# A change to a kernel

A Trainium2 kernel in raw Bass for eight cores. Each change is traced through the code before it is run; then its result is given, and at the end why.

## The inputs

From the reference program:

~~~python
kernel_name = 'mk_recurrent_d1_jaxref_1024_0486b5'
def setup_inputs(seed: int = 0):
    np.random.seed(seed)
    _w = jnp.asarray
    def _L0_attn_setup():
        import jax, jax.numpy as jnp
        import numpy as np
        NUM_HEADS = 16
        USE_MASKING = True
        NEG_INF = -1000000000.0
        key = jax.random.key(seed)
        k1, k2 = jax.random.split(key)
        B, S, D = (2, 2048, 1024)
        x = jax.random.normal(k1, (B, S, D), dtype=jnp.float32)
        qkv_weights = jax.random.normal(k2, (D, 3 * D), dtype=jnp.float32) * (1.0 / np.sqrt(D))
        return {'x': x, 'qkv_weights': qkv_weights}
    _L0_attn_in = _L0_attn_setup()
    def _L0_ffn_setup():
        import jax, jax.numpy as jnp
        import numpy as np
        B, S, IN, OUT = (4, 8192, 1024, 1024)
        EPS = 1e-06
        def _xla_quantized_matmul(x2d, weight_q, weight_scale):
            amax = jnp.max(jnp.abs(x2d), axis=-1, keepdims=True)
            x_scale = jnp.maximum(amax, EPS) / 127.0
            x_q = jnp.clip(jnp.round(x2d / x_scale), -128, 127).astype(jnp.int8)
            acc = jax.lax.dot_general(x_q, weight_q, (((1,), (1,)), ((), ())), preferred_element_type=jnp.int32)
            return acc.astype(jnp.float32) * x_scale * weight_scale[None, :]
        key = jax.random.key(seed)
        k1, k2, k3, k4 = jax.random.split(key, 4)
        x = jax.random.normal(k1, (B, S, IN), dtype=jnp.float32)
        weight_q = jax.random.randint(k2, (OUT, IN), -128, 128, dtype=jnp.int32).astype(jnp.int8)
        weight_scale = jax.random.uniform(k3, (OUT,), dtype=jnp.float32, minval=0.001, maxval=0.01)
        bias = jax.random.normal(k4, (OUT,), dtype=jnp.float32) * 0.01
        return {'x': x, 'weight_q': weight_q, 'weight_scale': weight_scale, 'bias': bias}
    _L0_ffn_in = _L0_ffn_setup()
    _d = {
        "L0_attn_x": _L0_attn_in["x"],
        "L0_attn_qkv_weights": _L0_attn_in["qkv_weights"],
        "L0_ffn_weight_q": _L0_ffn_in["weight_q"],
        "L0_ffn_weight_scale": _L0_ffn_in["weight_scale"],
        "L0_ffn_bias": _L0_ffn_in["bias"],
    }
    _x0 = _d["L0_attn_x"]
    _d["L0_attn_x"] = jax.random.normal(jax.random.fold_in(jax.random.key(seed), 1), (4, 4096, 1024), dtype=_x0.dtype)
    del _x0
    return _d
~~~

## The kernel

This version passes the check below. Parts that the changes do not touch are left out, as marked.

~~~python
import numpy as np
import ml_dtypes
import concourse.bass as bass
import concourse.mybir as mybir
from contextlib import ExitStack
from concourse.bass_utils import run_bass_kernel_spmd
F32 = mybir.dt.float32
BF16 = mybir.dt.bfloat16
I8 = mybir.dt.int8
AF = mybir.ActivationFunctionType
ALU = mybir.AluOpType
AX = mybir.AxisListType
# ... lines 13 to 36 stand in the diff
        self.place = {}
# ... lines 38 to 54 stand in the diff
        return (n - 4) % self.NT
    def residuals(self):
        seq, self.added = [], []
        for e in self.seq:
            seq.append(e)
            if e == self.begun:
                seq.extend((("res", 0), ("res", 1)))
            if e[0] in ("gt", "out"):
                self.added.append(e)
                seq.append(("res", len(self.added) + 1))
        self.seq = [e for e in seq if e[0] != "res" or e[1] < len(self.added)]
# ... lines 66 to 73 stand in the diff
                add(("tr", i + 1))
            add(("kk", i))
            if i + 3 < NT:
                add(("norm", i + 3))
            if i + NX < NT:
                add(("load", i + NX))
            if i >= 1:
                add(("scat", i - 1))
            if i + 4 < NT:
                add(("stats", i + 4))
            for at, kind in ((6, "wv"), (11, "wq"), (16, "w8"), (20, "cst")):
                if i == at:
                    add((kind,))
        add(("scat", NT - 1))
    def fillers(self):
        NT, NC, NU = self.NT, self.NC, len(self.units)
        at = {x: n for n, x in enumerate(self.units)}
# ... lines 91 to 116 stand in the diff
        later = []
        gated = set()
        outs = []
        now = {"u": -1, "ffn": -1}
        def later_upto(upto):
            for item in sorted(it for it in later if it[0] <= upto):
                if item not in later:
                    continue
                later.remove(item)
                kind, n = item[1]
                if kind == "th":
                    seq.append(("th", n))
                    later.append((now["u"] + 2, ("gate", n)))
                elif kind == "pq":
                    seq.append(item[1])
                    later.append((now["u"] + 2, ("xtq", n)))
                elif kind == "xtq":
                    pass
                elif kind != "gate":
                    seq.append(item[1])
                elif n >= 4:
                    seq.append(("gt", n))
                else:
                    seq.append(("gm", n))
                    gated.add(n)
                    flush()
        def all_later(kinds):
            while any(it[1][0] in kinds for it in later):
                later_upto(min(it[0] for it in later if it[1][0] in kinds))
        def flush():
            while outs and len(gated) == 4:
                seq.append(("out", outs.pop(0)))
        def prepare(n):
            if n + 1 < NT:
                later.append((now["u"] + 1, ("pl", n + 1)))
            if n < NT:
                for ahead, kind in ((1, "pn"), (3, "pm"), (5, "pq")):
                    later.append((now["u"] + ahead, (kind, n)))
        def begin(g):
            groups.remove(g)
            e = g["e"]
            if e[0] == "xt":
# ... lines 159 to 174 stand in the diff
            return 2.0 if e[0] == "xt" else 1.0
        def pace(u):
            most = 0.0
            w = sum(weight(e) for e in open_group)
            r, v = 0.0, u
            for g in groups:
                while v < g["by"] and v < NU:
                    r += room[v]
                    v += 1
                w += g["w"]
                most = max(most, w / max(r, 0.5))
            return most
        def may(g, u):
            if g["e"][0] in ("xt", "f"):
                first = next(h for h in groups if h["e"][0] in ("xt", "f"))
                if first is not g or g["e"][0] == "xt" and any(
                        it[1][0] == "pq" or it[1][0] == "xtq" for it in later):
                    return False
            return g["after"] < u
        def demand(e):
            while e not in have:
                if open_group:
                    step()
# ... lines 198 to 229 stand in the diff
                    if g is None:
                        credit = min(credit, 2.0)
                        break
                    if g["e"][0] == "f" and seq[-1] == ("xt", g["e"][1]):
                        credit = min(credit, 4.0)
                        break
                    begin(g)
                if credit < weight(open_group[0]):
                    break
                credit -= weight(open_group[0])
                step()
        while groups or open_group:
            if not open_group:
                begin(groups[0])
            step()
        all_later(("th", "gate"))
        while pend:
            av(pend.pop(0))
def build_program(S=4096):
    NT = S // 128
    NC = S // TC
# ... lines 251 to 258 stand in the diff
    wq_h = nc.dram_tensor("wq", [D, DL], F32, kind="ExternalInput").ap()
    wk_h = nc.dram_tensor("wk", [D, DL], F32, kind="ExternalInput").ap()
    wv_h = nc.dram_tensor("wv", [D, DL], F32, kind="ExternalInput").ap()
    w8_h = nc.dram_tensor("w8", [D, DL], I8, kind="ExternalInput").ap()
    wsc_h = nc.dram_tensor("wsc", [DL], F32, kind="ExternalInput").ap()
    bia_h = nc.dram_tensor("bia", [DL], F32, kind="ExternalInput").ap()
    idb_h = nc.dram_tensor("idb", [128, 128], BF16, kind="ExternalInput").ap()
    out_h = nc.dram_tensor("out", [S, DL], F32, kind="ExternalOutput").ap()
    stack = ExitStack()
    def sb(name, shape, dt, st=stack):
        return st.enter_context(nc.sbuf_tensor(name, shape, dt))
    def ps(name, shape, dt):
# ... lines 271 to 277 stand in the diff
    Wq = sb("Wq", [128, 8, DL], BF16)
    w8s = sb("w8s", [128, 8, DL], BF16)
    idb = sb("idb_s", [128, 128], BF16)
    nhalf = sb("nhalf", [128, 1], F32)
    mv = sb("mv", [128, NT, 2], F32)
    bnst = sb("bnst", [128, 2, 12], F32)
# ... lines 284 to 299 stand in the diff
    wkst = [w[:].rearrange("p k f -> p (k f)").bitcast(F32).rearrange("p (k f) -> p k f", f=DL)
            for w in (Wq, w8s)]
    eT = [sb(f"eT{i}", [128, 1024], BF16) for i in range(NE)]
    x2 = [sb(f"x2_{i}", [128, D], F32) for i in range(2)]
# ... lines 304 to 319 stand in the diff
    s_cst, s_id, s_st = sem("const_in"), sem("ident_in"), sem("out_at")
# ... lines 321 to 326 stand in the diff
    s_xn = [sem("act_xn"), sem("pool_xnb")]
    s_tr, s_xT, s_k, s_sca = sem("pe_tr"), sem("act_xnT"), sem("pe_k"), sem("dve_scatter")
    s_pn, s_pmx, s_pq1, s_pq = sem("pool_xn"), sem("dve_max"), sem("dve_quant1"), sem("dve_quant")
# ... lines 330 to 346 stand in the diff
    def sync_program(s):
        for e in plan.seq:
            if e[0] == "wk":
                for j in range(4):
                    s.dma_start(out=staged(j), in_=wk_h[256 * j:256 * j + 256, :].rearrange(
                        "(kk p) f -> p kk f", p=128)).then_inc(s_wk[j], 16)
            elif e[0] == "load":
                i = e[1]
# ... lines 355 to 357 left out
            elif e[0] == "pl":
                n, i = e[1], plan.token(e[1])
                if n < 2:
                    s.wait_ge(s_k, NT)
                else:
                    s.wait_ge(s_pq, n - 1)
                s.dma_start(out=x2[n % 2][:], in_=x_h[128 * i:128 * i + 128, :]).then_inc(s_x2[n % 2], 16)
            elif e[0] == "res":
                m = e[1]
                src, n = plan.added[m]
                if m >= 2:
                    s.wait_ge(s_res, m - 1)
                if src == "gt":
                    i = plan.token(n)
# ... lines 372 to 384 stand in the diff
    def pool_program(g):
        g.memset(nhalf[:], -0.5).then_inc(s_half, 1)
        for e in plan.seq:
            if e[0] == "wv":
                g.dma_start(**weights(Wv, wv_h)).then_inc(s_wv, 16)
            elif e[0] == "cast":
                for j in (1, 3):
                    g.wait_ge(s_wk[j], 16)
                    g.tensor_copy(Wk[:, 2 * j:2 * j + 2, :], staged(j)).then_inc(s_wkc[1], 1)
            elif e[0] == "wq":
                for h in (0, 1):
                    g.wait_ge(s_wkc[h], 2)
                g.dma_start(**weights(Wq, wq_h)).then_inc(s_wq, 16)
            elif e[0] == "w8":
                g.dma_start(**weights(w8s, w8_h)).then_inc(s_w8, 16)
            elif e[0] == "stats":
# ... lines 401 to 403 left out
                g.tensor_scalar_add(vpe[:, b:b + 1], mv[:, i, 1:2], EPS_LN).then_inc(s_vpe, 1)
# ... lines 405 to 409 left out
                g.tensor_scalar(nmr[:, i:i + 1], mv[:, i, 0:1], rstd[:, i:i + 1], -1.0,
                                ALU.mult, ALU.mult).then_inc(s_nmr, 1)
            elif e[0] == "norm" and e[1] % 2 == 1:
                i = e[1]
                if i >= 3:
                    g.wait_ge(s_tr, i - 2)
                g.wait_ge(s_nmr, i + 1)
                g.tensor_scalar(xnb[i % 3][:], xst[i % NX][:], rstd[:, i:i + 1], nmr[:, i:i + 1],
                                ALU.mult, ALU.add).then_inc(s_xn[1], 1)
            elif e[0] == "pn":
                n, i = e[1], plan.token(e[1])
# ... lines 421 to 433 stand in the diff
            elif e[0] in ("gt", "out"):
                m = plan.added.index(e)
                if e[0] == "gt":
# ... lines 437 to 444 stand in the diff
                g.tensor_tensor(a, a, r, ALU.add).then_inc(s_res, 1)
    def vector_program(v):
        v.memset(v_aug[:, :, :, 64:65], 2.0).then_inc(s_ones, 1)
        for e in plan.seq:
            if e[0] == "stats":
                i = e[1]
                b = i % 2
                v.wait_ge(s_x[i % NX], 16 * (i // NX + 1))
                for h in (0, 1):
                    v.bn_stats(bnst[:, b, 6 * h:6 * h + 6],
                               xst[i % NX][:, 512 * h:512 * h + 512]).then_inc(s_bn, 1)
                v.wait_ge(s_bn, 2 * i + 2)
# ... lines 457 to 466 stand in the diff
                v.wait_ge(s_pn, n + 1)
                v.reduce_max(amx[:, col], x2[n % 2][:], AX.X, apply_absolute_value=True).then_inc(s_pmx, 1)
                v.wait_ge(s_pmx, 4 * n + 1)
                v.tensor_scalar_max(amx[:, col], amx[:, col], EPS_Q).then_inc(s_pmx, 1)
                v.wait_ge(s_pmx, 4 * n + 2)
                v.tensor_scalar_mul(xsc[:, col], amx[:, col], INV127)
                v.reciprocal(qinv[:, col], amx[:, col]).then_inc(s_pmx, 1)
                v.wait_ge(s_pmx, 4 * n + 3)
                v.tensor_scalar_mul(qinv[:, col], qinv[:, col], 127.0).then_inc(s_pmx, 1)
            elif e[0] == "pq":
                n = e[1]
                v.wait_ge(s_pmx, 4 * n + 4)
                v.tensor_scalar(x2[n % 2][:], x2[n % 2][:], qinv[:, n:n + 1], MAGIC,
                                ALU.mult, ALU.add).then_inc(s_pq1, 1)
                v.wait_ge(s_pq1, n + 1)
                if n >= 1:
                    v.wait_ge(s_bank, plan.bank("xt", n - 1) + 1)
                v.tensor_scalar_sub(xqb[:], x2[n % 2][:], MAGIC).then_inc(s_pq, 1)
# ... lines 485 to 509 stand in the diff
                c, j = i // 4, i % 4
# ... lines 511 to 517 stand in the diff
                v.wait_ge(s_th, n + 1)
                v.scalar_tensor_tensor(gB[:, n, :], th[:], 1.0, z1[:],
# ... lines 520 to 539 stand in the diff
        a.dma_start(out=idb[:], in_=idb_h).then_inc(s_id, 16)
        for e in plan.seq:
            if e[0] == "cast":
                for j in (0, 2):
                    a.wait_ge(s_wk[j], 16)
                    a.activation(Wk[:, 2 * j:2 * j + 2, :], staged(j), AF.Copy).then_inc(s_wkc[0], 1)
            elif e[0] == "cst":
                a.dma_start(out=wscB[:], in_=wsc_h.partition_broadcast(128)).then_inc(s_cst, 16)
                a.dma_start(out=biaB[:], in_=bia_h.partition_broadcast(128)).then_inc(s_cst, 16)
            elif e[0] == "norm" and e[1] % 2 == 0:
                i = e[1]
                if i >= 3:
                    a.wait_ge(s_tr, i - 2)
                a.wait_ge(s_nmr, i + 1)
                a.activation(xnb[i % 3][:], xst[i % NX][:], AF.Identity, bias=nmr[:, i:i + 1],
                             scale=rstd[:, i:i + 1]).then_inc(s_xn[0], 1)
            elif e[0] == "tr":
                i = e[1]
# ... lines 558 to 564 stand in the diff
                a.wait_ge(s_z, i + 1)
# ... lines 566 to 587 stand in the diff
                    t.wait_ge(s_xT, i - 1)
                t.wait_ge(s_xn[i % 2], i // 2 + 1)
                for k in range(8):
                    ins = t.transpose(pv[:, 128 * k:128 * k + 128],
                                      xnb[i % 3][:, 128 * k:128 * k + 128], idb[:])
                ins.then_inc(s_tr, 1)
            elif e[0] == "kk":
# ... lines 595 to 598 left out
                        t.wait_ge(s_wkc[h], 2)
                if i >= 4:
                    t.wait_ge(s_sca, i - 3)
                t.wait_ge(s_xT, i + 1)
                for m in (0, 1):
                    for k in range(8):
                        for h in (0, 1):
# ... lines 606 to 674 stand in the diff
                    t.wait_ge(s_exp, u + 1)
# ... lines 676 to 693 stand in the diff
    with nc.Block() as block:
        @block.sync
        def _(s):
            sync_program(s)
        @block.gpsimd
        def _(g):
            pool_program(g)
# ... lines 701 to 712 left out
def _get_nc(S):
    if S not in _NC_CACHE:
        _NC_CACHE[S] = build_program(S)
    return _NC_CACHE[S]
def kernel(L0_attn_x, L0_attn_qkv_weights, L0_ffn_weight_q, L0_ffn_weight_scale,
           L0_ffn_bias):
    x = np.asarray(L0_attn_x)
    W = np.asarray(L0_attn_qkv_weights)
    w8 = np.asarray(L0_ffn_weight_q)
    wsc = np.asarray(L0_ffn_weight_scale)
    bia = np.asarray(L0_ffn_bias)
    B, S, D_ = x.shape
    assert D_ == D
    ident_b = np.eye(128, dtype=ml_dtypes.bfloat16)
    nc = _get_nc(S)
    in_maps = []
    for c in range(8):
        b, half = c // 2, c % 2
        hs = DL * half
        in_maps.append({
# ... lines 733 to 739 stand in the diff
            "bia": np.ascontiguousarray(bia[hs:hs + DL]),
            "idb": ident_b,
        })
    res = run_bass_kernel_spmd(nc, in_maps, core_ids=list(range(8)))
    out = np.empty((B, S, D), dtype=np.float32)
    for c in range(8):
        b, half = c // 2, c % 2
        out[b][:, DL * half:DL * half + DL] = np.asarray(res.results[c]["out"])
    return out
~~~

## The check

Each version is built for the chip and then run in the instruction-level simulator with its race detector on. The run must end, and the outputs must be finite and agree with the reference within bounds. A version can fail by a data race, a semaphore race, a deadlock, NaN or inf, wrong values, a read of memory that it has not written, or a refusal by the build. The simulator fills memory that was never written with NaN and refuses most reads of bytes that still belong to an earlier tile.

## Change 1, to the kernel above

~~~diff
--- before.py
+++ after.py
@@ -13,24 +13,26 @@
 D = 1024
 DL = 512
 NPAIR = 4
+NH = 8
 TC = 512
 EPS_LN = 1e-5
 EPS_Q = 1e-6
 INV127 = 1.0 / 127.0
 MAGIC = 12582912.0
-NE = 9
+NE = 6
+NQ = 5
 NX = 6
 FFN = (0, 0, 1, 3, 5, 7, 8, 8)
-LAG, HOLD = 3, 4
+LAG, HOLD = 3, 1
 class Plan:
     def __init__(self, NT, NC):
         self.NT, self.NC = NT, NC
         self.seq = []
-        self.units = [(c, P, jb) for c in range(NC) for P in range(NPAIR) for jb in range(4 * c + 4)]
-        self.group = {(c, P): n for n, (c, P) in enumerate((c, P) for c in range(NC) for P in range(NPAIR))}
+        self.units = [(c, h, w) for c in range(NC) for h in range(NH) for w in range(2 * c + 2)]
+        self.group = {(c, h): n for n, (c, h) in enumerate((c, h) for c in range(NC) for h in range(NH))}
         self.ends = {}
-        for u, (c, P, jb) in enumerate(self.units):
-            self.ends[c, P] = u
+        for u, (c, h, w) in enumerate(self.units):
+            self.ends[c, h] = u
         self.first_part()
         self.second_part()
         self.residuals()
@@ -38,17 +40,31 @@
         count = {}
         for e in self.seq:
             kind = e[0]
-            if kind in ("q", "f", "v") and e[-1] < 7:
+            if kind in ("q", "f", "v") and e[-2:] != (1, 7):
                 continue
-            key = e[:-1] if kind in ("q", "f", "v") else e
+            key = e[:-2] if kind in ("q", "f", "v") else e
             for name in (kind,) + (("bank",) if kind in ("q", "f", "v", "xt") else ()) + (
-                    ("gate",) if kind in ("gt", "gm", "out") else ()):
+                    ("gate",) if kind in ("gt", "gm", "out") else ()) + (
+                    ("nth",) if kind in ("q", "f", "v") else ()):
                 self.place[name, key] = count.get(name, 0)
+            if kind == "xt":
+                self.place["turned", key] = count.get("nth", 0) % 2
                 count[name] = count.get(name, 0) + 1
     def at(self, *key):
         return self.place[key[0], key]
     def bank(self, *key):
         return self.place["bank", key]
+    def pieces(self, u):
+        c, h, w = self.units[u]
+        if w < 2 * c:
+            return ((2 * w, 0, 0), (2 * w + 1, 0, 512))
+        if w == 2 * c:
+            return ((4 * c, 0, 0), (4 * c + 3, 384, 128))
+        return ((4 * c + 1, 128, 0), (4 * c + 2, 256, 256))
+    def nth(self, *key):
+        return self.place["nth", key]
+    def turned(self, n):
+        return self.place["turned", ("xt", n)]
     def gate(self, *key):
         return self.place["gate", key]
     def token(self, n):
@@ -66,8 +82,8 @@
     def first_part(self):
         NT, add = self.NT, self.seq.append
         for e in (("load", 0), ("load", 1), ("wk",), ("load", 2), ("load", 3), ("load", 4), ("load", 5),
-                  ("stats", 0), ("stats", 1), ("cast",), ("norm", 0), ("norm", 1), ("stats", 2),
-                  ("stats", 3), ("norm", 2), ("tr", 0)):
+                  ("stats", 0), ("norm", 0), ("cast",), ("stats", 1), ("norm", 1), ("tr", 0), ("stats", 2),
+                  ("stats", 3), ("norm", 2)):
             add(e)
         for i in range(NT):
             if i + 1 < NT:
@@ -91,26 +107,24 @@
         groups = []
         for c in range(NC):
             for f in range(NPAIR):
-                by = at[c, f, 0] - 2
-                if f:
-                    by = min(by, at[c, 0, 4 * c + 3])
-                groups.append({"e": ("q", c, f), "w": 8.0, "by": by, "after": self.ends[c - 1, f] if c else -1})
+                by = min(at[c, 2 * f, 0] - 5, at[c, 0, 2 * c + 1] if f else NU)
+                before = NPAIR * c + f - NQ
+                after = self.ends[before // NPAIR, 2 * (before % NPAIR) + 1] if before >= 0 else -1
+                groups.append({"e": ("q", c, f), "w": 16.0, "by": by, "after": after})
             for j in range(4):
-                groups.append({"e": ("v", 4 * c + j), "w": 8.0, "by": at[c, 0, 4 * c + j], "after": -1})
-        dues = [at[c, 0, 0] + 4 * (4 * c + 4) * (j + 1) // FFN[c] - 4 for c in range(NC) for j in range(FFN[c])]
+                by = at[c, 0, 2 * c + (j in (1, 2))]
+                groups.append({"e": ("v", 4 * c + j), "w": 16.0, "by": by, "after": -1})
+        dues = [at[c, 0, 0] + NH * (2 * c + 2) * (j + 1) // FFN[c] - 4 for c in range(NC) for j in range(FFN[c])]
         for n, by in enumerate(dues):
-            after = self.ends[self.token(n) // 4, NPAIR - 1] + LAG if n >= 4 else -1
+            after = self.ends[self.token(n) // 4, NH - 1] + LAG if n >= 4 else -1
             groups.append({"e": ("xt", n), "w": 2.0, "by": by - 6, "after": -1})
-            groups.append({"e": ("f", n), "w": 8.0, "by": by, "after": after})
+            groups.append({"e": ("f", n), "w": 16.0, "by": by, "after": after})
         groups.sort(key=lambda g: g["by"])
         return groups
     def second_part(self):
         NT, NC, units, seq = self.NT, self.NC, self.units, self.seq
         NU = len(units)
-        room = []
-        for c, P, jb in units:
-            jj = jb - 4 * c
-            room.append((1.0, 0.5, 0.0, 0.0)[jj] if jj > 0 else 1.0)
+        room = [1.0 if w < 2 * c else 0.6 for c, h, w in units]
         groups = self.fillers()
         have = set()
         open_group = []
@@ -159,16 +173,16 @@
                 all_later(("pl", "pn", "pm", "pq"))
                 open_group.append(e)
             else:
-                open_group.extend(e + (k,) for k in range(8))
+                open_group.extend(e + (half, k) for half in (0, 1) for k in range(8))
         def step():
             e = open_group.pop(0)
-            if e[0] == "f" and e[2] == 7:
+            if e[0] == "f" and e[2:] == (0, 7):
                 all_later(("th", "gate"))
             seq.append(e)
             if e[0] == "xt":
                 prepare(e[1] + 1)
-            elif e[-1] == 7:
-                have.add(e[:-1])
+            elif e[-2:] == (1, 7):
+                have.add(e[:-2])
                 if e[0] == "f":
                     later.append((now["u"] + 4, ("th", e[1])))
         def weight(e):
@@ -198,32 +212,31 @@
                 else:
                     begin(next(g for g in groups if g["e"] == e))
         def av(u):
-            c, P, jb = units[u]
-            if P == 0:
-                demand(("v", jb))
+            c, h, w = units[u]
+            if h == 0:
+                for jb, o, base in self.pieces(u):
+                    demand(("v", jb))
             seq.append(("av", u))
-            if jb == 4 * c + 3:
-                seq.append(("no", self.group[c, P]))
-                if c == NC - 1:
-                    outs.append(self.group[c, P])
+            if w == 2 * c + 1:
+                seq.append(("no", self.group[c, h]))
+                if c == NC - 1 and h % 2:
+                    outs.append(h // 2)
                     flush()
         seq.append(("pl", 0))
         self.begun = seq[-1]
         prepare(0)
         pend = []
         credit = 0.0
-        for u in range(0, NU, 2):
-            c, P, jb = units[u]
-            now["u"] = u + 1
-            demand(("q", c, P))
-            for v in (u, u + 1):
-                seq.append(("sc", v))
-                pend.append(v)
-            if not any(units[v][2] == 4 * units[v][0] + 3 for v in pend[:-2]):
-                later_upto(u + 1)
+        for u, (c, h, w) in enumerate(units):
+            now["u"] = u
+            demand(("q", c, h // 2))
+            seq.append(("sc", u))
+            pend.append(u)
+            if not any(units[v][2] == 2 * units[v][0] + 1 for v in pend[:-1]):
+                later_upto(u)
             while len(pend) > LAG and not (units[pend[0]][2] == 0 and len(pend) <= LAG + HOLD):
                 av(pend.pop(0))
-            credit += (room[u] + room[u + 1]) * pace(u)
+            credit += room[u] * pace(u)
             while credit > 0.0:
                 if not open_group:
                     g = next((g for g in groups if may(g, u)), None)
@@ -251,8 +264,7 @@
     G = S // 64
     plan = Plan(NT, NC)
     units = plan.units
-    NG = len(plan.group)
-    chunk_pair = {n: cp for cp, n in plan.group.items()}
+    chunk_head = {n: ch for ch, n in plan.group.items()}
     nc = bass.Bass("TRN2", target_bir_lowering=False)
     x_h = nc.dram_tensor("x", [S, D], F32, kind="ExternalInput").ap()
     xr_h = nc.dram_tensor("xr", [S, DL], F32, kind="ExternalInput").ap()
@@ -271,7 +283,7 @@
         return stack.enter_context(nc.psum_tensor(name, shape, dt))
     def sem(name):
         return stack.enter_context(nc.semaphore(name))
-    kT = sb("kT", [128, NPAIR, S], BF16)
+    kT = sb("kT", [128, 4 * G, 64], BF16)
     v_aug = sb("v_aug", [128, NT, 8, 65], BF16)
     xnT = sb("xnT", [128, NC, 8, TC], BF16)
     Wv = sb("Wv", [128, 8, DL], BF16)
@@ -284,16 +296,14 @@
     vpe = sb("vpe", [128, 2], F32)
     rstd = sb("rstd", [128, NT], F32)
     nmr = sb("nmr", [128, NT], F32)
-    amx = sb("amx", [128, NT], F32)
-    qinv = sb("qinv", [128, NT], F32)
+    amx, qinv = mv[:, :, 0], mv[:, :, 1]
     xsc = sb("xsc", [128, NT], F32)
-    linv = sb("linv", [128, 2, 4], F32)
+    linv = [sb(f"linv{i}", [128, 4], F32) for i in range(2)]
     wscB = sb("wscB", [128, DL], F32)
     biaB = sb("biaB", [128, DL], F32)
-    qT = sb("qT", [128, NPAIR, TC], BF16)
+    qT = sb("qT", [128, 2, NQ, TC], BF16)
     first = ExitStack()
     Wk = sb("Wk", [128, 8, DL], BF16, first)
-    Wkv = Wk[:].rearrange("p k (q h d) -> p k q h d", q=NPAIR, h=2)
     xst = [sb(f"xst{i}", [128, D], F32, first) for i in range(NX)]
     xnb = [sb(f"xnb{i}", [128, D], BF16, first) for i in range(3)]
     first.close()
@@ -304,16 +314,16 @@
     xqb = sb("xqb", [128, D], BF16)
     xqT = [sb(f"xqT{i}", [128, 8, 128], BF16) for i in range(2)]
     gB = sb("gB", [128, 4, DL], BF16)
+    oS = [sb(f"oS{i}", [128, 4, 65], F32) for i in range(2)]
     z1 = sb("z1", [128, DL], F32)
     th = sb("th", [128, DL], F32)
     xres = [sb(f"xres{i}", [128, 512], F32) for i in range(2)]
     att = [xnT[:, c, :, :].rearrange("p k n -> p (k n)").bitcast(F32).rearrange(
         "p (t n) -> p t n", t=4) for c in range(NC)]
     sT = [ps(f"sT{i}", [128, 1024], F32) for i in range(2)]
-    O = ps("O", [128, 1024], F32)
-    pm = [ps(f"pm{i}", [128, 512], F32) for i in range(2)]
-    Ov = O[:].rearrange("p (h x) -> p h x", h=2)[:, :, 0:260].rearrange(
-        "p h (t e) -> p h t e", e=65)
+    O = ps("O", [128, 2, 512], F32)
+    pm = ps("pm", [128, 2, 512], F32)
+    pmb = pm[:].bitcast(BF16)
     s_wk = [sem(f"wk_in{j}") for j in range(4)]
     s_wv, s_wq, s_w8 = (sem(n) for n in ("wv_in", "wq_in", "w8_in"))
     s_wkc = [sem("act_wk"), sem("pool_wk")]
@@ -321,6 +331,7 @@
     s_x = [sem(f"x_in{i}") for i in range(NX)]
     s_x2 = [sem(f"x2_in{i}") for i in range(2)]
     s_xr = [sem(f"xr_in{i}") for i in range(2)]
+    s_qsw = [sem(f"q_swapped{i}") for i in range(NQ)]
     s_half, s_ones = sem("pool_nhalf"), sem("dve_ones")
     s_bn, s_agg = sem("dve_bnstats"), sem("dve_aggr")
     s_vpe, s_rst, s_nmr = sem("pool_vpe"), sem("pool_rstd"), sem("pool_nmr")
@@ -330,17 +341,19 @@
     s_bank, s_free = sem("pe_bank"), sem("dve_bank")
     s_z, s_th, s_gt1, s_gate = sem("pool_z"), sem("act_tanh"), sem("dve_gate1"), sem("dve_gate")
     s_sc, s_exp, s_msk, s_av = sem("pe_scores"), sem("act_exp"), sem("pool_mask"), sem("pe_av")
-    s_li, s_O, s_res = sem("dve_linv"), sem("dve_O"), sem("pool_out")
+    s_O, s_li, s_att, s_res = sem("dve_O"), sem("dve_linv"), sem("dve_att"), sem("pool_out")
+    s_half1 = sem("pe_half")
     def weights(dst, src):
         return dict(out=dst[:], in_=src.rearrange("(kk p) f -> p kk f", p=128))
     def rows(h, c, P):
         return h[TC * c:TC * c + TC, 128 * P:128 * P + 128].rearrange("(t p) d -> p t d", p=128)
-    def diagonal(u):
-        c, P, jb = units[u]
-        return jb - 4 * c
+    def qplace(c, f):
+        return (NPAIR * c + f) % NQ, (NPAIR * c + f) // NQ
+    def columns(b):
+        return slice(256 * (b % 2), 256 * (b % 2) + 256)
     masked = {}
-    for u in range(len(units)):
-        if diagonal(u) >= 0:
+    for u, (c, h, w) in enumerate(units):
+        if w >= 2 * c:
             masked[u] = len(masked)
     def staged(j):
         return wkst[j // 2][:, 2 * (j % 2):2 * (j % 2) + 2, :]
@@ -372,13 +385,19 @@
                     s.dma_start(out=xres[m % 2][:], in_=xr_h[128 * i:128 * i + 128, :]).then_inc(s_xr[m % 2], 16)
                 else:
                     s.dma_start(out=xres[m % 2][:].rearrange("p (t d) -> p t d", t=4),
-                                in_=rows(xr_h, *chunk_pair[n])).then_inc(s_xr[m % 2], 16)
+                                in_=rows(xr_h, NC - 1, n)).then_inc(s_xr[m % 2], 16)
+            elif e[0] == "q" and e[-2:] == (1, 7):
+                c, f = e[1:3]
+                p, n = qplace(c, f)
+                s.wait_ge(s_free, plan.bank("q", c, f) + 1)
+                for r in (0, 64):
+                    s.dma_start(out=qT[64 - r:128 - r, 1, p, :], in_=qT[r:r + 64, 0, p, :]).then_inc(s_qsw[p], 16)
             elif e[0] == "gt":
                 i = plan.token(e[1])
                 s.wait_ge(s_res, plan.added.index(e) + 1)
                 s.dma_start(out=out_h[128 * i:128 * i + 128, :], in_=att[i // 4][:, i % 4, :]).then_inc(s_st, 16)
             elif e[0] == "out":
-                c, P = chunk_pair[e[1]]
+                c, P = NC - 1, e[1]
                 s.wait_ge(s_res, plan.added.index(e) + 1)
                 s.dma_start(out=rows(out_h, c, P), in_=att[c][:, :, 128 * P:128 * P + 128]).then_inc(s_st, 16)
         s.wait_ge(s_st, 16 * NT)
@@ -421,13 +440,15 @@
                 g.wait_ge(s_x2[n % 2], 16 * (n // 2 + 1))
                 g.tensor_scalar(x2[n % 2][:], x2[n % 2][:], rstd[:, i:i + 1], nmr[:, i:i + 1],
                                 ALU.mult, ALU.add).then_inc(s_pn, 1)
-            elif e[0] == "f" and e[2] == 7:
+            elif e[0] == "f" and e[2:] == (1, 7):
                 g.wait_ge(s_free, plan.bank("f", e[1]) + 1)
                 g.tensor_tensor(z1[:], z1[:], biaB[:], ALU.add).then_inc(s_z, 1)
             elif e[0] == "sc" and e[1] in masked:
                 u = e[1]
-                o = 128 * diagonal(u)
-                dg = eT[u % NE][:].rearrange("p (b n) -> p b n", b=2)[:, :, o:o + 128]
+                (jb, o, base), (jb2, o2, base2) = plan.pieces(u)
+                apart = base2 + o2 - base - o
+                dg = eT[u % NE][:, base + o:base + o + 2 * apart].rearrange(
+                    "p (b n) -> p b n", b=2)[:, :, 0:128]
                 g.wait_ge(s_exp, u + 1)
                 g.affine_select(dg, dg, [[0, 2], [1, 128]], ALU.is_ge, 0.0, base=0,
                                 channel_multiplier=-1).then_inc(s_msk, 1)
@@ -437,8 +458,7 @@
                     i = plan.token(e[1])
                     a, r = att[i // 4][:, i % 4, :], xres[m % 2][:]
                 else:
-                    c, P = chunk_pair[e[1]]
-                    a = att[c][:, :, 128 * P:128 * P + 128]
+                    a = att[NC - 1][:, :, 128 * e[1]:128 * e[1] + 128]
                     r = xres[m % 2][:].rearrange("p (t d) -> p t d", t=4)
                 g.wait_ge(s_xr[m % 2], 16 * (m // 2 + 1))
                 g.wait_ge(s_gate, plan.gate(*e) + 1)
@@ -457,10 +477,9 @@
                 v.bn_aggr(mv[:, i, :], bnst[:, b, :]).then_inc(s_agg, 1)
             elif e[0] == "scat":
                 i = e[1]
-                kd = kT[:, :, :].rearrange("p q (d m) -> p q d m", m=G)
                 v.wait_ge(s_k, i + 1)
-                v.tensor_copy(kd[:, :, :, 2 * i:2 * i + 2], kbank(i).rearrange(
-                    "p (m q d) -> p q d m", m=2, q=NPAIR)).then_inc(s_sca, 1)
+                v.tensor_copy(kT[:, :, 2 * i:2 * i + 2], kbank(i).rearrange(
+                    "p (m a) -> p a m", m=2)).then_inc(s_sca, 1)
             elif e[0] == "pm":
                 n = e[1]
                 col = slice(n, n + 1)
@@ -485,25 +504,28 @@
             elif e[0] == "xt":
                 n, b = e[1], plan.bank(*e)
                 v.wait_ge(s_bank, b + 1)
-                v.tensor_copy(xqT[n % 2][:], pm[b % 2][:].bitcast(BF16).rearrange(
-                    "p (k f) -> p k f", k=8)).then_inc(s_free, 1)
-            elif e[0] == "v" and e[2] == 7:
-                i, b = e[1], plan.bank(*e[:2])
+                v.tensor_copy(xqT[n % 2][:].rearrange("p k (r t) -> p r k t", r=2),
+                              pmb[:, ::-1 if plan.turned(n) else 1, 512 * (b % 2):512 * (b % 2) + 512].rearrange(
+                                  "p r (k t) -> p r k t", k=8)).then_inc(s_free, 1)
+            elif e[0] == "v" and e[-2:] == (1, 7):
+                i, b = e[1], plan.bank(*e[:-2])
                 v.wait_ge(s_bank, b + 1)
-                v.tensor_copy(v_aug[:, i, :, 0:64], pm[b % 2][:].rearrange(
-                    "p (h e) -> p h e", h=8)).then_inc(s_free, 1)
-            elif e[0] == "q" and e[3] == 7:
-                b = plan.bank(*e[:3])
+                v.tensor_copy(v_aug[:, i, :, 0:64].rearrange("p (g h) e -> p g h e", g=2),
+                              pm[:, :, columns(b)].rearrange("p g (h e) -> p g h e", h=4)).then_inc(s_free, 1)
+            elif e[0] == "q" and e[-2:] == (1, 7):
+                c, f, b = e[1], e[2], plan.bank(*e[:-2])
                 v.wait_ge(s_bank, b + 1)
-                v.tensor_scalar_mul(qT[:, e[2], :], pm[b % 2][:], 0.125).then_inc(s_free, 1)
-            elif e[0] == "f" and e[2] == 7:
-                n, b = e[1], plan.bank(*e[:2])
+                v.tensor_copy(qT[:, 0, qplace(c, f)[0], :].rearrange("p (g n) -> p g n", g=2),
+                              pm[:, :, columns(b)]).then_inc(s_free, 1)
+            elif e[0] == "f" and e[-2:] == (1, 7):
+                n, b = e[1], plan.bank(*e[:-2])
                 v.wait_ge(s_bank, b + 1)
                 if n == 0:
                     v.wait_ge(s_cst, 32)
                 else:
                     v.wait_ge(s_gate, plan.gate("gt" if n > 4 else "gm", n - 1) + 1)
-                v.scalar_tensor_tensor(z1[:], pm[b % 2][:], xsc[:, n:n + 1], wscB[:],
+                v.scalar_tensor_tensor(z1[:].rearrange("p (g n) -> p g n", g=2), pm[:, :, columns(b)],
+                                       xsc[:, n:n + 1], wscB[:].rearrange("p (g n) -> p g n", g=2),
                                        ALU.mult, ALU.mult).then_inc(s_free, 1)
             elif e[0] == "gt":
                 n, i = e[1], plan.token(e[1])
@@ -511,7 +533,7 @@
                 v.wait_ge(s_th, n + 1)
                 v.scalar_tensor_tensor(th[:], th[:], 1.0, z1[:], ALU.add, ALU.mult).then_inc(s_gt1, 1)
                 v.wait_ge(s_gt1, n - 3)
-                v.wait_ge(s_O, NPAIR * c + NPAIR)
+                v.wait_ge(s_att, NH * c + NH)
                 v.tensor_tensor(att[c][:, j, :], att[c][:, j, :], th[:], ALU.mult).then_inc(s_gate, 1)
             elif e[0] == "gm":
                 n = e[1]
@@ -520,20 +542,23 @@
                                        ALU.add, ALU.mult).then_inc(s_gate, 1)
             elif e[0] == "no":
                 n = e[1]
-                c, P = chunk_pair[n]
-                v.wait_ge(s_av, plan.ends[c, P] + 1)
-                v.reciprocal(linv[:], Ov[:, :, :, 64]).then_inc(s_li, 1)
+                c, h = chunk_head[n]
+                v.wait_ge(s_av, plan.ends[c, h] + 1)
+                v.reduce_sum(oS[n % 2][:].rearrange("p t e -> p (t e)"),
+                             O[:, :, 0:260].rearrange("p r n -> p n r"), AX.X).then_inc(s_O, 1)
+                v.wait_ge(s_O, n + 1)
+                v.reciprocal(linv[n % 2][:], oS[n % 2][:, :, 64]).then_inc(s_li, 1)
                 v.wait_ge(s_li, n + 1)
-                if P == 0:
+                if h == 0:
                     v.wait_ge(s_bank, 1 + max([plan.bank("q", c, f) for f in range(NPAIR)]
                                               + [plan.bank("v", 4 * c + j) for j in range(4)]))
-                v.tensor_tensor(att[c][:, :, 128 * P:128 * P + 128].rearrange(
-                    "p t (h e) -> p h t e", h=2), Ov[:, :, :, 0:64],
-                    linv[:].unsqueeze(3).to_broadcast([128, 2, 4, 64]), ALU.mult).then_inc(s_O, 1)
+                v.tensor_tensor(att[c][:, :, 64 * h:64 * h + 64], oS[n % 2][:, :, 0:64],
+                                linv[n % 2][:].unsqueeze(2).to_broadcast([128, 4, 64]),
+                                ALU.mult).then_inc(s_att, 1)
             elif e[0] == "out":
-                c, P = chunk_pair[e[1]]
-                a = att[c][:, :, 128 * P:128 * P + 128]
-                v.wait_ge(s_O, e[1] + 1)
+                P = e[1]
+                a = att[NC - 1][:, :, 128 * P:128 * P + 128]
+                v.wait_ge(s_att, NH * (NC - 1) + 2 * P + 2)
                 v.wait_ge(s_gate, plan.gate("gm", 3) + 1)
                 v.tensor_tensor(a, a, gB[:, :, 128 * P:128 * P + 128], ALU.mult).then_inc(s_gate, 1)
     def scalar_program(a):
@@ -558,7 +583,7 @@
                 c, j = i // 4, i % 4
                 a.wait_ge(s_tr, i + 1)
                 a.activation(xnT[:, c, :, 128 * j:128 * j + 128],
-                             pm[i % 2][:].bitcast(BF16).rearrange("p (k f) -> p k f", k=8),
+                             pmb[:, i % 2, :].rearrange("p (k f) -> p k f", k=8),
                              AF.Copy).then_inc(s_xT, 1)
             elif e[0] == "th":
                 i = e[1]
@@ -566,22 +591,36 @@
                 a.activation(th[:], z1[:], AF.Tanh, scale=0.5).then_inc(s_th, 1)
             elif e[0] == "sc":
                 u = e[1]
-                o = 128 * max(0, diagonal(u))
+                (jb, o, base), (jb2, o2, base2) = plan.pieces(u)
+                used = slice(base + o, base2 + 512)
                 a.wait_ge(s_sc, u + 1)
-                a.activation(eT[u % NE][:].rearrange("p (b n) -> p b n", b=2)[:, :, o:512],
-                             sT[u % 2][:].rearrange("p (b n) -> p b n", b=2)[:, :, o:512],
-                             AF.Exp).then_inc(s_exp, 1)
+                a.activation(eT[u % NE][:, used], sT[u % 2][:, used], AF.Exp, scale=0.125).then_inc(s_exp, 1)
     def tensor_program(t):
         def bank_free(b):
             if b >= 2:
                 t.wait_ge(s_free, b - 1)
             else:
-                t.wait_ge(s_xT, NT - 1 + b)
+                t.wait_ge(s_xT, NT)
+        def group(e, left, right):
+            half, k = e[-2:]
+            b, n = plan.bank(*e[:-2]), plan.nth(*e[:-2])
+            if half == 1 and k == 0:
+                t.wait_ge(s_half1, 2 * n + 2)
+            for r in (0, 1):
+                g = r ^ half ^ n % 2
+                ins = t.matmul(pm[:, g, columns(b)], left[64 * r:64 * r + 64],
+                               right[64 * r:64 * r + 64, 256 * g:256 * g + 256],
+                               start=(half == 0 and k == 0), stop=(half == 1 and k == 7),
+                               skip_group_check=True)
+                if half == 0 and k == 7:
+                    ins.then_inc(s_half1, 1)
+            if half == 1 and k == 7:
+                ins.then_inc(s_bank, 1)
         exps = 0
         for e in plan.seq:
             if e[0] == "tr":
                 i = e[1]
-                pv = pm[i % 2][:].bitcast(BF16)
+                pv = pmb[:, i % 2, :]
                 if i == 0:
                     t.wait_ge(s_id, 16)
                 if i >= 2:
@@ -606,69 +645,61 @@
                             ins = t.matmul(
                                 kbank(i)[64 * h:64 * h + 64, 256 * m:256 * m + 256],
                                 xnT[:, c, k, 128 * j + 64 * m:128 * j + 64 * m + 64],
-                                Wkv[:, k, :, h, :], start=(k == 0), stop=(k == 7))
+                                Wk[:, k, 256 * h:256 * h + 256], start=(k == 0), stop=(k == 7))
                 ins.then_inc(s_k, 1)
             elif e[0] == "xt":
-                i, b = e[1], plan.bank(*e)
-                pv = pm[b % 2][:].bitcast(BF16)
+                n, b = e[1], plan.bank(*e)
                 bank_free(b)
-                t.wait_ge(s_pq, i + 1)
+                t.wait_ge(s_pq, n + 1)
                 for k in range(8):
-                    ins = t.transpose(pv[:, 128 * k:128 * k + 128],
-                                      xqb[:, 128 * k:128 * k + 128], idb[:])
+                    for r in (0, 1):
+                        at = 512 * (b % 2) + 64 * k
+                        ins = t.transpose(pmb[:, r ^ plan.turned(n), at:at + 64],
+                                          xqb[64 * r:64 * r + 64, 128 * k:128 * k + 128],
+                                          idb[64 * r:64 * r + 64, 64 * r:64 * r + 64])
                 ins.then_inc(s_bank, 1)
             elif e[0] == "v":
-                i, k = e[1:]
-                b = plan.bank("v", i)
-                if k == 0:
-                    bank_free(b)
+                i, half, k = e[1:]
+                if half == 0 and k == 0:
+                    bank_free(plan.bank("v", i))
                     if i == 0:
                         t.wait_ge(s_wv, 16)
-                ins = t.matmul(pm[b % 2][:], xnT[:, i // 4, k, 128 * (i % 4):128 * (i % 4) + 128],
-                               Wv[:, k, :], start=(k == 0), stop=(k == 7))
-                if k == 7:
-                    ins.then_inc(s_bank, 1)
+                group(e, xnT[:, i // 4, k, 128 * (i % 4):128 * (i % 4) + 128], Wv[:, k, :])
             elif e[0] == "q":
-                c, f, k = e[1:]
-                b = plan.bank("q", c, f)
-                if k == 0:
-                    bank_free(b)
+                c, f, half, k = e[1:]
+                if half == 0 and k == 0:
+                    bank_free(plan.bank("q", c, f))
                     if c == 0 and f == 0:
                         t.wait_ge(s_wq, 16)
-                ins = t.matmul(pm[b % 2][:], Wq[:, k, 128 * f:128 * f + 128], xnT[:, c, k, :],
-                               start=(k == 0), stop=(k == 7))
-                if k == 7:
-                    ins.then_inc(s_bank, 1)
+                group(e, Wq[:, k, 128 * f:128 * f + 128], xnT[:, c, k, :])
             elif e[0] == "f":
-                i, k = e[1:]
-                b = plan.bank("f", i)
-                if k == 0:
-                    if i == 0:
+                n, half, k = e[1:]
+                if half == 0 and k == 0:
+                    if n == 0:
                         t.wait_ge(s_w8, 16)
-                    t.wait_ge(s_free, max(b - 1, plan.bank("xt", i) + 1))
-                ins = t.matmul(pm[b % 2][:], xqT[i % 2][:, k, :], w8s[:, k, :],
-                               start=(k == 0), stop=(k == 7))
-                if k == 7:
-                    ins.then_inc(s_bank, 1)
+                    t.wait_ge(s_free, max(plan.bank("f", n) - 1, plan.bank("xt", n) + 1))
+                group(e, xqT[n % 2][:, k, :], w8s[:, k, :])
             elif e[0] == "sc":
                 u = e[1]
-                c, P, jb = units[u]
-                o = 128 * max(0, diagonal(u))
+                c, h, w = units[u]
+                p, n = qplace(c, h // 2)
                 if u == 0:
                     t.wait_ge(s_sca, NT)
                 if u >= 2 and u - 1 > exps:
                     t.wait_ge(s_exp, u - 1)
                     exps = u - 1
-                if jb == 0:
-                    t.wait_ge(s_free, plan.bank("q", c, P) + 1)
-                for h in (0, 1):
-                    ins = t.matmul(sT[u % 2][:, 512 * h + o:512 * h + 512],
-                                   kT[64 * h:64 * h + 64, P, 128 * jb:128 * jb + 128],
-                                   qT[64 * h:64 * h + 64, P, o:512], start=True, stop=True)
+                if w == 0 and h % 2 == 0:
+                    t.wait_ge(s_qsw[p], 32 * n + 32)
+                for jb, o, base in plan.pieces(u):
+                    r = jb % 2
+                    at = 32 * h + 2 * (jb // 2)
+                    ins = t.matmul(sT[u % 2][:, base + o:base + 512],
+                                   kT[64 * r:64 * r + 64, at:at + 2, :].rearrange("p a m -> p (a m)"),
+                                   qT[64 * r:64 * r + 64, int(r != h % 2), p, o:512], start=True, stop=True)
                 ins.then_inc(s_sc, 1)
             elif e[0] == "av":
                 u = e[1]
-                c, P, jb = units[u]
+                c, h, w = units[u]
                 if u in masked:
                     t.wait_ge(s_msk, masked[u] + 1)
                 elif u + 1 > exps:
@@ -676,18 +707,19 @@
                     exps = u + 1
                 if u == 0:
                     t.wait_ge(s_ones, 1)
-                elif jb == 0:
-                    t.wait_ge(s_O, plan.group[c, P])
-                if P == 0:
-                    t.wait_ge(s_free, plan.bank("v", jb) + 1)
-                for h in (0, 1):
-                    for it in range(max(0, diagonal(u)), 4):
-                        ins = t.matmul(
-                            O[:, 512 * h + 65 * it:512 * h + 65 * it + 65],
-                            eT[u % NE][:, 512 * h + 128 * it:512 * h + 128 * it + 128],
-                            v_aug[:, jb, 2 * P + h, :],
-                            start=(jb == 0 and it == 0), stop=(jb == 4 * c + it),
-                            skip_group_check=True)
+                elif w == 0:
+                    t.wait_ge(s_O, plan.group[c, h])
+                if h == 0:
+                    t.wait_ge(s_free, 1 + max(plan.bank("v", jb) for jb, o, base in plan.pieces(u)))
+                for jb, o, base in plan.pieces(u):
+                    for it in range(o // 128, 4):
+                        for r in (0, 1):
+                            ins = t.matmul(
+                                O[:, r, 65 * it:65 * it + 65],
+                                eT[u % NE][64 * r:64 * r + 64, base + 128 * it:base + 128 * it + 128],
+                                v_aug[64 * r:64 * r + 64, jb, h, :],
+                                start=(jb == 0 and it == 0), stop=(jb == 4 * c + min(it, 2)),
+                                skip_group_check=True)
                 ins.then_inc(s_av, 1)
     def kbank(i):
         return sT[i // 2 % 2][:, 512 * (i % 2):512 * (i % 2) + 512]
@@ -733,7 +765,8 @@
             "x": np.ascontiguousarray(x[b]),
             "xr": np.ascontiguousarray(x[b][:, hs:hs + DL]),
             "wq": np.ascontiguousarray(W[:, hs:hs + DL]),
-            "wk": np.ascontiguousarray(W[:, D + hs:D + hs + DL]),
+            "wk": np.ascontiguousarray(W[:, D + hs:D + hs + DL].reshape(D, NH, 16, 2, 2).transpose(
+                0, 3, 1, 2, 4).reshape(D, DL)),
             "wv": np.ascontiguousarray(W[:, 2 * D + hs:2 * D + hs + DL]),
             "w8": np.ascontiguousarray(w8[hs:hs + DL, :].T),
             "wsc": np.ascontiguousarray(wsc[hs:hs + DL]),
~~~

### Trace

1. The diff, in order.
- Constants: NE 9→6, new NQ=5 and NH=8, HOLD 1. Units become (c, h, w).
- `Plan` numbering: group keys drop two fields; new names "nth" and "turned"; lines inserted beside `count[name]`.
- New `pieces`, `nth`, `turned`; first-part order; fillers and pacing.
- Buffers: kT, qT (5 slots, two halves), oS, linv; amx and qinv move into mv; PSUM pm becomes [128, 2, 512].
- Semaphores: s_qsw, s_half1, s_att.
- SP: swapped-q DMAs. Pool: mask view. DVE: xt, v, q, f, no, out. ACT: exp over one run. PE: `group`, split transposes, sc and av in 64-row halves.
- Host: permuted wk columns.

2. Numbering. After the change the lines read `for name in (kind,) + ...:` / `self.place[name, key] = count.get(name, 0)` / `if kind == "xt":` / `self.place["turned", key] = count.get("nth", 0) % 2` / `count[name] = count.get(name, 0) + 1`. The `if` is indented by twelve columns, level with the `for`, and the unchanged `count[name]` line by sixteen.
Does `count[name]` still belong to the loop? No: the dedent to `if` ends the loop, so `count[name]` is the second statement under `if kind == "xt":`. It runs only for xt entries, once each, with `name` left at the last element of the tuple, which for xt is "bank".

3. Values by hand. For every q, v and f before the first xt, `count.get("bank", 0)` is 0, so all of them have bank 0. After the first xt it is 1. "nth" is never counted, so `nth` is 0 for every group and `turned` is 0. "gate" is never counted, so every gate number is 0. The keys all exist, so no lookup fails while the program is built.

4. First part. The tr and kk branches take `i % 2` and `kbank(i)`, not plan.bank. The new order puts norm 0 before cast, and stats 1 after it. ACT's norm 0 needs s_nmr≥1, which comes from stats 0; the cast needs only s_wk. No cycle appears in the printed waits; some stats lines are left out. Nothing closes a ring here.

5. First trips of the second part. The filler list for c=0 has `by = min(at[c, 2 * f, 0] - 5, at[c, 0, 2 * c + 1] if f else NU)`: q(0,0) gives −5, q(0,1) gives 4−5=−1, v0 and v3 give 0, and q(0,2), q(0,3), v1, v2 give 1. FFN[0] and FFN[1] are 0, so no xt is due until c=2. All these early groups therefore carry bank 0.

6. Group q(0,0). PE runs `bank_free(0)`, which is `t.wait_ge(s_xT, NT)`, then half 0, then `t.wait_ge(s_half1, 2)`, then half 1, and s_bank reaches 1. DVE waits `s_bank, b + 1` = 1 and copies `pm[:, :, columns(0)]`, columns 0..255 of both banks. s_free reaches 1. SP waits s_free≥1 and swaps the halves. PE's sc 0 waits `s_qsw[0]`≥32, so PE goes past this point only after that copy. The first group is ordered.

7. Group q(0,1). Does its copy wait for its matmuls? PE writes `pm[:, g, columns(b)]` with b=0 again, the same bytes. DVE waits `s_bank` ≥ 0+1 = 1, already met by q(0,0). After its first copy DVE can go straight to `v.tensor_copy(qT[:, 0, qplace(c, f)[0], :]...`, reading columns 0..255 while PE fills them. In the other branches of the early DVE program no printed wait demands s_bank=2. The suspicion is followed to a failure: a VectorE read and a TensorE write of the same PSUM bytes with no order. The Trainium skill's PSUM page says two engines on one bank and quadrant at once raise PSUM_COLLISION, with wrong data.

8. The other direction. Does v0 wait for the q(0,1) copy? `bank_free(0)` again asks only for s_xT≥32, long met, where bank 2 was meant to ask `s_free` ≥ 1. v0 would overwrite the same columns with `start=True`, without any wait on DVE. This is a second unordered pair.

9. Row tiles. `g = r ^ half ^ n % 2` with n=0 always. Half 1 has row tile 1 on bank 0; the next group's half 0 has row tile 0 on bank 0. `s_half1` ≥ 2 has been met since the first group, so from the second group the half exchange is not held either. The skill's PSUM page says different row tiles may not access one bank at the same time and that software must synchronise them. This is a third fault of the same kind.

10. Could a deadlock come earlier? The damaged wait values are smaller than the intended ones: s_bank, s_free, s_half1 and s_gate targets all shrink. A smaller threshold does not create a new block. The s_qsw threshold `32 * n + 32` comes from `qplace`, which is intact. No hang follows.

11. Could the build refuse it first? SBUF per partition: kT 32768, v_aug 33280, xnT 65536, three weights 24576, idb 256, qT 10240, wscB and biaB 4096, small tensors 780: 171532. The second set is eT 12288, x2 8192, xqb 2048, xqT 4096, gB 4096, oS 2080, z1 and th 4096, xres 4096: 40992. The first set that shares its place is Wk 8192, xst 24576, xnb 6144: 38912. The sum is 212524 against about 208 KiB, so it just fits. PSUM is sT 4 banks, O 2, pm 2: exactly 8.

12. New operands, briefly. `O[:, r, ...]` gives each row tile its own bank, and `reduce_sum` over O reads one PSUM tensor. The xt transposes put r on bank r. kT's slice from `at = 32 * h + 2 * (jb // 2)` ends at most at 32·7+30+2=256=4G, in bounds. The wk permutation sends dim 4a+2b+e of a head to column group b, matching `Wk[:, k, 256 * h:...]`, with 2-token-block scatter `2 * i:2 * i + 2`. The d order in kT is a permutation question for values only and would surface later than the race.

13. Semaphore races. s_bank is incremented by PE alone and s_free by DVE alone, in program order, so a low threshold is met early rather than by rival increments. That leaves memory order as the first complaint.

14. Weighing. The misplaced `count[name]` line collapses the bank numbers, and q(0,1)'s copy against its own matmuls is met first, right after sc 0, with v0's overwrite and the row tiles behind it. The missing order holds on every schedule, since no semaphore connects the pair. Wrong values would follow too, but the race detector is expected to speak first.

Verdict before the run: it fails with a data race (chance of passing: 3 in 100).

### Result

The version failed with a data race.

~~~text
RaceCondition: Single-core race (core 0)
READ(qT) without proper synchronization with prior op WRITE(qT) which is DVE instruction #131, but this READ is only synchronized with DVE instructions through #130. The current op is SDMA packets on HWDGE queue of SP (qSPDynamicHW) engines 0,1,2,3,4,5,6,7,8,9,10,11,12,13,14,15 (#42 on engine 0).
Prior Instruction I-1357 : DVE TensorCopy out=[dt.bfloat16@qT_set+512:[[5120, 128], [1, 512]]] in=[dt.float32@pm_set:[[1024, 128], [512, 2], [1, 256]]]  update:S[dve_bank]++1
Current Instruction I-118 :  SP DMACopy out=[dt.bfloat16@qT_set+330752:[[5120, 64], [1, 512]]] in=[dt.bfloat16@qT_set+512:[[5120, 64], [1, 512]]] queue=qSPDynamicHW mode=Copy oob_is_err=True cce_op=AluOpType.bypass single_packet=False ant_dge_precooked=False  update:S[q_swapped1]+=16
Prior Instruction Traceback:
  File 
~~~

## Trying a fix

Step 2 found this fault. DVE #131 is q(0,1)'s copy into `qT` slot 1, element 512; SP's swap reads it after waiting for `s_free` ≥ 1, which #130 satisfies. The dedented `count[name]` line must number every name inside the loop again.

~~~diff
--- before.py
+++ after.py
@@ -48,7 +48,7 @@
                     ("nth",) if kind in ("q", "f", "v") else ()):
                 self.place[name, key] = count.get(name, 0)
+                count[name] = count.get(name, 0) + 1
             if kind == "xt":
                 self.place["turned", key] = count.get("nth", 0) % 2
-                count[name] = count.get(name, 0) + 1
     def at(self, *key):
         return self.place[key[0], key]
~~~

q(0,1) gets bank 1 again, so its swap waits for `s_free` ≥ 2. With `nth` counted, half 1 of group n and half 0 of group n+1 share the row-tile placement, as does an xt between them. The remaining risks are first use of the reversed `::-1` view, larger wait counts that could expose a deadlock, and PE and DVE now sharing the banks of `pm` at disjoint columns. A pass is likely. Chance of passing: 84 in 100.

The patched version failed with a data race.

~~~text
PsumBankConflict: PSUM bank conflict (core 0): DVE READ(pm) and the earlier PE WRITE(pm) both use PSUM bank 6, partitions 0-31, and nothing orders them: the earlier instruction is PE instruction #1361 and engine DVE is only synchronized with PE instructions through #1346. Two engines may not access one 2048-byte PSUM bank within the same 32-partition quadrant at the same time, reads included and whether or not their bytes overlap (here partitions 0-127 on PE and 0-127 on DVE): the bank is one single-ported RAM per partition and the hardware does not arbitrate. On trn2 the NEFF runs to completion and NRT reports TRAINIUM_NC_ERROR_TYPE_PSUM_COLLISION (NRT_EXEC_COMPLETED_WITH_ERR, code 1004), a colliding read can return corrupted data and a colliding Activation or DVE write is mostly dropped; measured for every pairing of a PE write, an Activation read or write and a DVE read or write in one block, clean across quadrants and across banks. Order the two with a semaphore wait, or put them on different banks. (neuron-cc's scheduler fences such pairs, in a pass concourse does not run; Tile 
~~~

### A second try, on top of the first

The first fault is gone; another that it hid now shows. Before the second part PE issues 32·8 transposes and 32·32 kk matmuls, 1280. With q(0,0), sc 0 and q(0,1) that makes 1280+32+2+32 = 1346, the DVE's synchronized point. The DVE copies q(0,1) from bank 6. PE #1361 is v0's half 0, k=7, r=0, also in bank 6. v0 has number 2, and `bank_free(2)` waits for only `s_free` ≥ 1, the q(0,0) copy. Change 1 made `columns(b)` alternate within both banks of `pm`, so disjoint columns no longer mean separate banks. Number b must wait for b copies. `f` has its own `plan.bank("f", n) - 1` and the same slip; `xt`, `v` and `q` use `bank_free`. PSUM is full at 8 banks, so a wait is the cure. The message's end is cut.

~~~diff
--- before.py
+++ after.py
@@ -598,6 +598,6 @@
     def tensor_program(t):
         def bank_free(b):
-            if b >= 2:
-                t.wait_ge(s_free, b - 1)
+            if b >= 1:
+                t.wait_ge(s_free, b)
             else:
                 t.wait_ge(s_xT, NT)
@@ -678,5 +678,5 @@
                     if n == 0:
                         t.wait_ge(s_w8, 16)
-                    t.wait_ge(s_free, max(plan.bank("f", n) - 1, plan.bank("xt", n) + 1))
+                    t.wait_ge(s_free, plan.bank("f", n))
                 group(e, xqT[n % 2][:, k, :], w8s[:, k, :])
             elif e[0] == "sc":
~~~

Every group or xt now starts after all earlier copies out of `pm`, so PE and DVE no longer meet in its banks. For `f`, its number is at least its xt's plus 1, so that wait stays covered. Each added wait points to an earlier plan entry. The remaining risk is a deadlock at a chunk's first `no`, which waits for `s_bank`: two groups of that chunk planned after it would block. Pacing puts them earlier. A further hidden fault is possible. Chance of passing: 84 in 100.

The patched version passed the check.

The run confirms the numbering fix together with the new waits; the patched version was not run on a chip. It cures both faults and gives up PE's next group or xt running beside DVE's copy. Both halves use both banks of `pm`, so that order is needed. The `f` line was not tested alone: when `f` directly follows its xt, the old `max` already equals `plan.bank("f", n)`. The check reported no further fault.

## Why change 1 failed

Two rules decide. From the code: a threshold must count the increment that follows the write; the in-loop `count[name]` secured that before. From the Trainium skill's PSUM page: different engines' accesses to one bank and quadrant need order even at disjoint columns; the separate tensors `pm[b % 2]` kept adjacent groups apart before. A chip would be harmed by both: early copies and swaps can read stale bytes, and bank meetings can corrupt reads.

The trace in hindsight. Steps 2 and 3 found the first fault. Step 14, "q(0,1)'s copy against its own matmuls is met first", is false: the first message reports SP's swap DMA reading `qT`. Step 6 quoted SP's wait and never tried it for q(0,1). Step 7, "while PE fills them", likely misses this as well: PE is held at sc 0 for `s_qsw[0]` ≥ 32, while DVE and SP need only counts of 1.

Step 8, "bank 2 was meant to ask `s_free` ≥ 1", names the intended wait, which is one too low: the second run met v0's matmuls beside the q(0,1) copy. The trace counted PSUM banks in step 11 and checked row tiles in step 9, but never asked, for the intended numbers, whether one group's DVE copy and the next group's matmuls use the same banks. In the patched version v0 waits for 2, and with nth counted the `s_half1` threshold rises for each group. No run reported step 9's fault.

To carry over. When semaphore thresholds come from a numbering pass, check after an edit to its loop that the counter still advances for every kind. Then evaluate each consumer's wait, DMA queues included, for the second group. Where a buffer's halves move into shared PSUM banks, recheck those waits by bank, not by column.
